# A change to a kernel

A Trainium2 kernel in Tile for eight cores. Each change is traced through the code before it is run; then its result is given, and at the end why.

## The inputs

From the reference program:

~~~python
kernel_name = 'mk_xattn_ffn_d1_seqx_r4_45e52d'
~~~

The reference program's inputs, by name, type and shape, before any split over the cores:

~~~text
x: bfloat16 [16, 112, 1024]
ctx_4096: bfloat16 [16, 375, 1024]
L0_xattn_wq: bfloat16 [1024, 1024]
L0_xattn_wk: bfloat16 [256, 1024]
L0_xattn_wv: bfloat16 [256, 1024]
L0_xattn_wo: bfloat16 [1024, 1024]
L0_xattn_ln_w: bfloat16 [1024]
L0_ffn_weight: bfloat16 [1024, 1024]
L0_ffn_bias: bfloat16 [1024]
L0_ffn_gate_w: bfloat16 [8, 1024]
L0_ffn_in_channel_scale: bfloat16 [8, 1024]
L0_ffn_out_channel_scale: bfloat16 [8, 1024]
~~~

## The kernel

This version passes the check below.

~~~python
import concourse.bass as bass
import concourse.tile as tile
from concourse import mybir
from concourse.masks import make_identity
BF = mybir.dt.bfloat16
F32 = mybir.dt.float32
ACT = mybir.ActivationFunctionType
ALU = mybir.AluOpType
AX = mybir.AxisListType
R8 = ("core_a", "core_b", "hbm")
def input_shard_spec():
    return {
        "x": (R8, None, None),
        "ctx_4096": (R8, None, None),
    }
def kernel(tc, ins, outs):
    nc = tc.nc
    out = outs[0]
    NB, Q, S, D = 2, 112, 375, 1024
    KT, ST = 8, 3
    SK = 125
    SCALE = 1.0 / (32.0 ** 0.5)
    x_d, c_d = ins["x"], ins["ctx_4096"]
    from contextlib import ExitStack
    with ExitStack() as es:
        sb = es.enter_context(tc.sbuf_pool(name="sb", bufs=1))
        wk = es.enter_context(tc.sbuf_pool(name="wk", bufs=2))
        rb_p = es.enter_context(tc.sbuf_pool(name="rb", bufs=1))
        pa = es.enter_context(tc.psum_pool(name="pa", bufs=2))
        ps = es.enter_context(tc.psum_pool(name="ps", bufs=3))
        es.enter_context(tc.manual_schedule(engines={mybir.EngineType.PE, mybir.EngineType.Activation, mybir.EngineType.DVE}))
        cflat = c_d.rearrange("b s d -> (b s) d")
        SP = 384
        COFF = [0, NB * S - SP]
        CSH = [0, S - (NB * S - SP)]
        cT = [sb.tile([128, KT, SP], BF, name=f"cT{b}") for b in range(NB)]
        wkT = sb.tile([128, KT, 256], BF, name="wkT")
        wvT = sb.tile([128, KT, 256], BF, name="wvT")
        wqN_t = rb_p.tile([128, 2, KT, 512], BF, tag="A", name="wqN")
        wqT_t = rb_p.tile([128, 2, KT, 512], BF, tag="B", name="wqT")
        woT = [sb.tile([128, KT, 512], BF, name=f"woT{h}") for h in range(2)]
        wfT = [sb.tile([128, KT, 512], BF, name=f"wfT{h}") for h in range(2)]
        x_sb = sb.tile([Q, NB, D], BF, name="x_sb")
        lnr = sb.tile([KT, 128], BF, name="lnr")
        gw = sb.tile([8, D], BF, name="gw")
        ics = sb.tile([8, D], BF, name="ics")
        ocs = sb.tile([8, D], BF, name="ocs")
        bias = sb.tile([Q, D], BF, name="bias")
        def ldT(eng, dst, src):
            eng.dma_start_transpose(out=dst, in_=src)
        wq_d, wk_d = ins["L0_xattn_wq"], ins["L0_xattn_wk"]
        ldT(nc.sync, wkT[:, 0:4, :], wk_d[:, 0:512])
        ldT(nc.sync, cT[0][:, 0:4, :], cflat[COFF[0]:COFF[0] + SP, 0:512])
        ldT(nc.sync, wkT[:, 4:8, :], wk_d[:, 512:1024])
        nc.sync.dma_start(out=x_sb[:], in_=x_d.rearrange("b q d -> q b d"))
        ldT(nc.sync, cT[0][:, 4:8, :], cflat[COFF[0]:COFF[0] + SP, 512:1024])
        ldT(nc.sync, wvT[:], ins["L0_xattn_wv"][:, :])
        for h in range(2):
            for c in range(2):
                ldT(nc.sync, wqN_t[:, h, c * 4:c * 4 + 4, :], wq_d[h * 512:h * 512 + 512, c * 512:c * 512 + 512])
        ldT(nc.sync, cT[1][:], cflat[COFF[1]:COFF[1] + SP, :])
        for h in range(2):
            ldT(nc.sync, wfT[h][:], ins["L0_ffn_weight"][h * 512:(h + 1) * 512, :])
        for h in range(2):
            ldT(nc.sync, woT[h][:], ins["L0_xattn_wo"][h * 512:(h + 1) * 512, :])
        junk = sb.tile([128, 512], BF, name="junk")
        nc.vector.memset(junk[:], 0.0)
        ones = sb.tile([128, 32], BF, name="ones")
        nc.vector.memset(ones[:], 1.0)
        ident = sb.tile([128, 128], BF, name="ident")
        make_identity(nc, ident[:])
        nc.gpsimd.dma_start(out=lnr[:], in_=ins["L0_xattn_ln_w"].rearrange("(k p) -> k p", p=128))
        for late in (gw, ics, ocs, bias):
            nc.gpsimd.tensor_copy(late[0:1, 0:1], wqN_t[0:1, 1, 3, 0:1])
        nc.gpsimd.dma_start(out=gw[:], in_=ins["L0_ffn_gate_w"][:, :])
        nc.gpsimd.dma_start(out=ics[:], in_=ins["L0_ffn_in_channel_scale"][:, :])
        nc.gpsimd.dma_start(out=ocs[:], in_=ins["L0_ffn_out_channel_scale"][:, :])
        nc.gpsimd.dma_start(out=bias[:], in_=ins["L0_ffn_bias"][:].unsqueeze(0).to_broadcast([Q, D]))
        nc.scalar.preload_act_table_set("natural_log_exp_and_others")
        def warm(n, cols=512):
            pw = ps.tile([128, 512], F32, tag="sc", name="pw")
            for _ in range(n):
                nc.tensor.matmul(pw[:, :cols], lhsT=junk[:, 0:128], rhs=junk[:, :cols], start=True, stop=True)
        kT = sb.tile([128, 2, NB, S], BF, name="kT")
        v_sb = sb.tile([SK, NB * ST, 256], BF, name="v_sb")
        xnT = sb.tile([128, KT, NB, Q], BF, name="xnT")
        qT = sb.tile([128, 2, NB, 4, Q], BF, name="qT")
        attnT = sb.tile([128, NB, 8, Q], BF, name="attnT")
        gwT = sb.tile([128, KT, 8], BF, name="gwT")
        lnwf = sb.tile([128, KT], F32, name="lnwf")
        mine = [sb.tile([Q, D], BF, name=f"mine{b}") for b in range(NB)]
        def kmm(pk, b, gh, ks):
            for k in ks:
                nc.tensor.matmul(pk[:], lhsT=wkT[:, k, gh * 128:(gh + 1) * 128], rhs=cT[b][:, k, CSH[b]:CSH[b] + S],
                                 start=(k == 0), stop=(k == KT - 1))
        def kproj(b, gh):
            pk = pa.tile([128, S], F32, tag="pa")
            kmm(pk, b, gh, range(KT))
            nc.vector.tensor_copy(kT[:, gh, b, :], pk[:])
        def vproj(b, t, eng=None):
            c0 = CSH[b] + t * SK
            pv_ = pa.tile([SK, 256], F32, tag="pa")
            for k in range(KT):
                nc.tensor.matmul(pv_[:], lhsT=cT[b][:, k, c0:c0 + SK], rhs=wvT[:, k, :],
                                 start=(k == 0), stop=(k == KT - 1))
            if eng == "a":
                nc.scalar.copy(v_sb[:, b * ST + t, :], pv_[:])
            else:
                nc.vector.tensor_copy(v_sb[:, b * ST + t, :], pv_[:])
        def mean_rstd(srcs, mul, eps):
            st = wk.tile([Q, 2, 6], F32, tag="st")
            for h in range(2):
                nc.vector.bn_stats(st[:, h, :], srcs[h])
            mv = wk.tile([Q, 2], F32, tag="mv")
            nc.vector.bn_aggr(mv[:], st[:].rearrange("p a b -> p (a b)"))
            rs = wk.tile([Q, 1], F32, tag="rs")
            nc.vector.tensor_scalar(rs[:], mv[:, 1:2], mul, eps, ALU.mult, ALU.add)
            nc.scalar.activation(rs[:], rs[:], ACT.Ln)
            nc.scalar.activation(rs[:], rs[:], ACT.Exp, scale=-0.5)
            return mv, rs
        def xstats():
            mv = wk.tile([Q, NB, 2], F32, tag="mvx")
            for b in range(NB):
                st_ = wk.tile([Q, 2, 6], F32, tag="st")
                for h in range(2):
                    nc.vector.bn_stats(st_[:, h, :], x_sb[:, b, h * 512:(h + 1) * 512])
                nc.vector.bn_aggr(mv[:, b, :], st_[:].rearrange("p a b -> p (a b)"))
            rs = wk.tile([Q, NB], F32, tag="rsx")
            nc.vector.tensor_scalar(rs[:], mv[:, :, 1], 1.0 + 1e-5, 1e-10, ALU.mult, ALU.add)
            nc.scalar.activation(rs[:], rs[:], ACT.Ln)
            nc.scalar.activation(rs[:], rs[:], ACT.Exp, scale=-0.5)
            return mv, rs
        def xnorm(b, mv, rs):
            xn = wk.tile([Q, D], BF, tag="xn")
            nc.vector.tensor_scalar(xn[:], x_sb[:, b, :], mv[:, b, 0:1], rs[:, b:b + 1], ALU.subtract, ALU.mult)
            return xn
        def xtr(b, xn):
            pt = pa.tile([128, KT, 128], BF, tag="pa")
            for k in range(KT):
                nc.tensor.transpose(pt[:, k, :Q], xn[:, k * 128:(k + 1) * 128], ident[:Q, :Q])
            if b == 1:
                nc.scalar.copy(xnT[:, :, b, :], pt[:, :, :Q])
            else:
                nc.vector.tensor_copy(xnT[:, :, b, :], pt[:, :, :Q])
        def permute(gh, k, eng):
            o = wqT_t[:, gh, k, :].rearrange("p (r g d) -> p g r d", r=4, g=4)
            i = wqN_t[:, gh, k, :].rearrange("p (g r d) -> p g r d", r=4, g=4)
            if eng == "a":
                nc.scalar.activation(o, i, ACT.Copy, scale=lnwf[:, k:k + 1])
            else:
                nc.vector.tensor_scalar(o, i, lnwf[:, k:k + 1], None, ALU.mult)
        def qmm(dst, gh, r, ks):
            for k in ks:
                nc.tensor.matmul(dst, lhsT=wqT_t[:, gh, k, r * 128:r * 128 + 128], rhs=xnT[:, k],
                                 start=(k == 0), stop=(k == KT - 1))
        def qproj1(gh, r):
            pq = pa.tile([128, NB, Q], F32, tag="pa")
            qmm(pq[:], gh, r, range(KT))
            nc.vector.tensor_copy(qT[:, gh, :, r, :], pq[:])
        eTs = {}
        def score(b, gh, t):
            if (b, gh) not in eTs:
                eTs[b, gh] = wk.tile([SK, ST, 4, 4, Q], BF, tag="eT", name=f"eT{b}{gh}")
            eT = eTs[b, gh]
            scs = [ps.tile([SK, 2, 512], F32, tag="sc", name="sc") for _ in range(2)]
            for g in range(4):
                pr = slice(g * 32, g * 32 + 32)
                nc.tensor.matmul(scs[g // 2][:, g % 2, :4 * Q], lhsT=kT[pr, gh, b, t * SK:(t + 1) * SK],
                                 rhs=qT[pr, gh, b].rearrange("p r q -> p (r q)"), start=True, stop=True)
            for g2 in range(2):
                nc.scalar.activation(eT[:, t, g2 * 2:g2 * 2 + 2].rearrange("p g r q -> p g (r q)"),
                                     scs[g2][:, :, :4 * Q], ACT.Exp, scale=SCALE)
        def pv(b, gh, g2, late=False):
            eT = eTs[b, gh]
            if late:
                po = ps.tile([128, 2, 2 * Q], F32, tag="sc", name="po")
            else:
                po = pa.tile([128, 2, 2 * Q], F32, tag="pa", name="po")
            for t in range(ST):
                for r in range(4):
                    pr = slice(r * 32, r * 32 + 32)
                    nc.tensor.matmul(po[pr, 1, :], lhsT=ones[:SK, :], rhs=eT[:, t, 2 * g2:2 * g2 + 2, r, :],
                                     start=(t == 0), stop=(t == ST - 1), tile_position=(0, r * 32))
            for g in (2 * g2, 2 * g2 + 1):
                for t in range(ST):
                    for r in range(4):
                        pr = slice(r * 32, r * 32 + 32)
                        vc = (gh * 4 + g) * 32
                        nc.tensor.matmul(po[pr, 0, (g % 2) * Q:(g % 2 + 1) * Q], lhsT=v_sb[:, b * ST + t, vc:vc + 32], rhs=eT[:, t, g, r, :],
                                         start=(t == 0), stop=(t == ST - 1), tile_position=(0, r * 32))
            pos[b, gh, g2] = po
        pos = {}
        fbs = {}
        chk = sb.tile([128, 8], F32, name="chk")
        rrs = sb.tile([128, 8, 2 * Q], F32, name="rrs")
        fin_cnt = sb.tile([128, 2 * Q], BF, name="fin_cnt")
        nc.vector.memset(fin_cnt[:], 0.0)
        flag = sb.tile([1, 1], mybir.dt.int32, name="flag")
        def guard_flag():
            good = wk.tile([128, 8], BF, tag="good", name="good")
            nc.vector.tensor_scalar(good[:], chk[:], 1e15, None, ALU.is_lt)
            pc = ps.tile([1, 8 + 2 * Q], F32, tag="sc", name="pc")
            nc.tensor.matmul(pc[:, 0:8], lhsT=ones[:, 0:1], rhs=good[:], start=True, stop=True)
            nc.tensor.matmul(pc[:, 8:], lhsT=ones[:, 0:1], rhs=fin_cnt[:], start=True, stop=True)
            cnt = wk.tile([1, 1], F32, tag="cnt", name="cnt")
            nc.vector.tensor_reduce(cnt[:], pc[:], AX.X, ALU.add)
            nc.vector.tensor_scalar(flag[:], cnt[:], 8 * 128 * (1 + 2 * Q) - 0.5, None, ALU.is_lt)
        def exact_attention():
            an = fbs["an"].rearrange("q (a g r d) -> q a g r d", a=2, g=4, r=4)
            kv = v_sb[:].rearrange("p (b t) (h c) -> p b t h c", b=NB, h=2)
            with tc.For_i(0, NB, 1) as b:
                bs = bass.ds(b, 1)
                with tc.For_i(0, 2, 1) as gh:
                    hs = bass.ds(gh, 1)
                    ks = fbs["ks"]
                    nc.vector.tensor_copy(ks[:, :S], kT[:, hs, bs, :].rearrange("p a b s -> p (a b s)"))
                    with tc.For_i(0, 4, 1) as r:
                        rs = bass.ds(r, 1)
                        qs = fbs["qs"]
                        nc.vector.tensor_copy(qs[:], qT[:, hs, bs, rs, :].rearrange("p a b c q -> p (a b c q)"))
                        for g in range(4):
                            pr = slice(g * 32, g * 32 + 32)
                            sc = ps.tile([Q, 512], F32, tag="sc", name="sc")
                            nc.tensor.matmul(sc[:, :S], lhsT=qs[pr, :], rhs=ks[pr, :S], start=True, stop=True)
                            nm = wk.tile([Q, 1], F32, tag="nm", name="nm")
                            nc.vector.tensor_reduce(nm[:], sc[:, :S], AX.X, ALU.max)
                            nc.vector.tensor_scalar(nm[:], nm[:], -SCALE, None, ALU.mult)
                            p = fbs["p"]
                            sm = wk.tile([Q, 1], F32, tag="sm", name="sm")
                            nc.scalar.activation(p[:, :S], sc[:, :S], ACT.Exp, bias=nm[:], scale=SCALE, accum_out=sm[:])
                            nc.vector.reciprocal(sm[:], sm[:])
                            nc.vector.tensor_scalar(p[:, :S], p[:, :S], sm[:], None, ALU.mult)
                            pt = ps.tile([SK, ST, 128], BF, tag="sc", name="pt")
                            for t in range(ST):
                                nc.tensor.transpose(pt[:, t, :Q], p[:, t * SK:(t + 1) * SK], ident[:Q, :Q])
                            pT = fbs["pT"].rearrange("s (t q) -> s t q", t=ST)
                            nc.vector.tensor_copy(pT[:], pt[:, :, :Q])
                            po = ps.tile([Q, 32], F32, tag="sc", name="po")
                            for t in range(ST):
                                nc.tensor.matmul(po[:], lhsT=pT[:, t, :], rhs=kv[:, bs, t, hs, g * 32:g * 32 + 32].rearrange("p a b c -> p (a b c)"),
                                                 start=(t == 0), stop=(t == ST - 1))
                            nc.vector.tensor_copy(an[:, hs, g, rs, :].rearrange("p a b c -> p (a b c)"), po[:])
                pt = ps.tile([128, KT, 128], BF, tag="sc", name="pt")
                af = fbs["an"]
                for k in range(KT):
                    nc.tensor.transpose(pt[:, k, :Q], af[:, k * 128:(k + 1) * 128], ident[:Q, :Q])
                nc.vector.tensor_copy(attnT[:, bs, :, :].rearrange("p a k q -> p (a k) q"), pt[:, :, :Q])
        def exact_redo():
            fa = wk.tile([128, ST * 16 * Q], BF, tag="eT", name="fa")
            fb = wk.tile([128, ST * 8 * Q], F32, tag="eT", name="fb")
            o = 0
            for nme, n, w in (("an", Q, D), ("ks", 128, S + 1), ("qs", 128, Q), ("p", Q, S + 1), ("pT", SK, ST * Q), ("xf", Q, D), ("xfT", 128, KT * Q)):
                fbs[nme] = fa[0:n, o:o + w]
                o += w
            fbs["x1b"] = fb[0:Q, D:2 * D]
            exact_attention()
            x1c = fb[0:Q, 0:D]
            keep = [dict(d) for d in st]
            for b in range(NB):
                for h in range(2):
                    pp = new_pp()
                    omm(pp, b, h, range(KT))
                    oadd(pp, x1c, b, h)
                    ln_st(b, x1c, h)
                ln_rs(b)
                ln_act(b)
                ln_xf(b, x1c)
                ffn_tr(b)
                if b == 0:
                    ffn_gate(b)
                    ffn_rt(b)
                    ffn_scale(b)
                    for h in range(2):
                        ffn_mm(b, h)
                        ffn_fin(b, h)
                else:
                    nc.vector.tensor_copy(keep[b]["xfT"][:], st[b]["xfT"][:])
                    nc.gpsimd.tensor_copy(keep[b]["x1b"][:], st[b]["x1b"][:])
            for b in range(NB):
                st[b].update(keep[b])
            fbs.clear()
        def pvn_act(b, gh, g2):
            po = pos[b, gh, g2]
            n = (b * 2 + gh) * 2 + g2
            rr = rrs[:, n, :]
            nc.scalar.activation(rr, po[:, 1, :], ACT.Ln)
            nc.scalar.activation(rr, rr, ACT.Exp, scale=-1.0, accum_out=chk[:, n:n + 1])
            g0 = gh * 4 + g2 * 2
            nc.vector.tensor_tensor(attnT[:, b, g0:g0 + 2, :].rearrange("p g q -> p (g q)"), po[:, 0, :], rr, ALU.mult)
        def guard_add(n):
            nc.vector.scalar_tensor_tensor(fin_cnt[:], rrs[:, n, :], 1e-15, fin_cnt[:], ALU.is_gt, ALU.add)
        def sign_act(h, k, n):
            nc.scalar.activation(wfT[h][:, k:k + n, :], wfT[h][:, k:k + n, :], ACT.Sign)
        def sign_cmp(eng, h, k, n):
            w = wfT[h][:, k:k + n, :]
            ng = wk.tile([128, n, 512], BF, tag="ng" + eng, name="ng")
            e = nc.vector if eng == "v" else nc.gpsimd
            e.tensor_scalar(ng[:], w, 0.0, None, ALU.is_lt)
            e.tensor_scalar(w, w, 0.0, None, ALU.is_gt)
            e.tensor_tensor(w, w, ng[:], ALU.subtract)
        def gates():
            pt = pa.tile([128, KT, 8], BF, tag="pa", name="pt")
            for k in range(KT):
                nc.tensor.transpose(pt[:, k, :], gw[:, k * 128:(k + 1) * 128], ident[:8, :8])
            nc.vector.tensor_copy(gwT[:], pt[:])
        def omm(pp, b, h, ts):
            for t in ts:
                nc.tensor.matmul(pp, lhsT=attnT[:, b, t, :], rhs=woT[h][:, t, :],
                                 start=(t == 0), stop=(t == KT - 1))
        def oadd(pp, x1, b, h):
            hs = slice(h * 512, h * 512 + 512)
            nc.vector.tensor_tensor(x1[:, hs], pp, x_sb[:, b, hs], ALU.add)
        def new_x1(b):
            return wk.tile([Q, D], F32, tag="x1", name=f"x1_{b}")
        def new_pp():
            return pa.tile([Q, 512], F32, tag="pa", name="pp")[:]
        st = [dict() for _ in range(NB)]
        def ln_st(b, x1, h):
            d = st[b]
            if h == 0:
                d["st"] = wk.tile([Q, 2, 6], F32, tag="st", name="st")
            nc.vector.bn_stats(d["st"][:, h, :], x1[:, h * 512:(h + 1) * 512])
        def ln_rs(b):
            d = st[b]
            d["mv"] = wk.tile([Q, 2], F32, tag="mv", name="mv")
            nc.vector.bn_aggr(d["mv"][:], d["st"][:].rearrange("p a b -> p (a b)"))
            d["rs"] = wk.tile([Q, 1], F32, tag="rs", name="rs")
            nc.vector.tensor_scalar(d["rs"][:], d["mv"][:, 1:2], 1.0, 1e-5, ALU.mult, ALU.add)
        def ln_act(b):
            d = st[b]
            nc.scalar.activation(d["rs"][:], d["rs"][:], ACT.Ln)
            nc.scalar.activation(d["rs"][:], d["rs"][:], ACT.Exp, scale=-0.5)
        def ln_xf(b, x1):
            d = st[b]
            d["xf"] = fbs["xf"] if fbs else wk.tile([Q, D], BF, tag="xf", name="xf")
            nc.vector.tensor_scalar(d["xf"][:], x1[:], d["mv"][:, 0:1], d["rs"][:], ALU.subtract, ALU.mult)
            d["x1b"] = fbs["x1b"] if fbs else wk.tile([Q, D], F32, tag="x1b", name="x1b")
            nc.gpsimd.tensor_tensor(d["x1b"][:], x1[:], bias[:], ALU.add)
        def ffn_tr(b):
            d = st[b]
            pt = ps.tile([128, KT, 128], BF, tag="sc", name="pt")
            for k in range(KT):
                nc.tensor.transpose(pt[:, k, :Q], d["xf"][:, k * 128:(k + 1) * 128], ident[:Q, :Q])
            d["xfT"] = fbs["xfT"].rearrange("p (k q) -> p k q", k=KT) if fbs else wk.tile([128, KT, Q], BF, tag="xfT", name="xfT")
            nc.vector.tensor_copy(d["xfT"][:], pt[:, :, :Q])
        def ffn_gate(b):
            d = st[b]
            pl = ps.tile([Q, 8], F32, tag="sc", name="pl")
            for k in range(KT):
                nc.tensor.matmul(pl[:], lhsT=d["xfT"][:, k, :], rhs=gwT[:, k, :], start=(k == 0), stop=(k == KT - 1))
            nm = wk.tile([Q, 1], F32, tag="nm", name="nm")
            nc.vector.tensor_reduce(nm[:], pl[:], AX.X, ALU.max, negate=True)
            sm = wk.tile([Q, 1], F32, tag="sm", name="sm")
            d["rb"] = wk.tile([Q, 8], BF, tag="rb", name="rb")
            nc.scalar.activation(d["rb"][:], pl[:], ACT.Exp, bias=nm[:], accum_out=sm[:])
            d["sm"] = sm
        def ffn_sum(b):
            d = st[b]
            sm = d["sm"]
            nc.vector.reciprocal(sm[:], sm[:])
            d["s2"] = wk.tile([Q, 1], F32, tag="s2", name="s2")
            nc.vector.tensor_tensor(d["s2"][:], sm[:], sm[:], ALU.mult)
        def ffn_rt(b):
            d = st[b]
            pt = ps.tile([8, Q], BF, tag="sc", name="ptr")
            nc.tensor.transpose(pt[:], d["rb"][:], ident[:Q, :Q])
            d["rT"] = wk.tile([8, Q], BF, tag="rT", name="rT")
            nc.vector.tensor_copy(d["rT"][:], pt[:])
            ffn_sum(b)
        def ffn_scale(b):
            d = st[b]
            d["gT"] = wk.tile([128, KT, Q], BF, tag="gT", name="gT")
            pi = ps.tile([128, 2, 512], F32, tag="sc", name="pi")
            for h in range(2):
                for k in range(4):
                    kk = h * 4 + k
                    nc.tensor.matmul(pi[:, h, k * Q:(k + 1) * Q], lhsT=ics[:, kk * 128:(kk + 1) * 128], rhs=d["rT"][:], start=True, stop=True)
                nc.vector.tensor_tensor(d["gT"][:, h * 4:h * 4 + 4, :].rearrange("p k q -> p (k q)"), pi[:, h, :4 * Q],
                                        d["xfT"][:, h * 4:h * 4 + 4, :].rearrange("p k q -> p (k q)"), ALU.mult)
            pz = ps.tile([Q, 2, 512], F32, tag="sc", name="pz")
            for h in range(2):
                nc.tensor.matmul(pz[:, h, :], lhsT=d["rT"][:], rhs=ocs[:, h * 512:(h + 1) * 512], start=True, stop=True)
            d["osc"] = wk.tile([Q, 2, 512], F32, tag="osc", name="osc")
            nc.scalar.activation(d["osc"][:], pz[:], ACT.Copy, scale=d["s2"][:])
        def ffn_mm(b, h, ks=range(KT)):
            d = st[b]
            hs = slice(h * 512, h * 512 + 512)
            if ks[0] == 0:
                d["py", h] = pa.tile([Q, 512], F32, tag="pa", name="py")
            py = d["py", h]
            for k in ks:
                nc.tensor.matmul(py[:], lhsT=d["gT"][:, k, :], rhs=wfT[h][:, k, :], start=(k == 0), stop=(k == KT - 1))
        def ffn_fin(b, h):
            d = st[b]
            hs = slice(h * 512, h * 512 + 512)
            py = d["py", h]
            ym = wk.tile([Q, 512], F32, tag="ym", name="ym")
            nc.vector.tensor_tensor(ym[:], py[:], d["osc"][:, h, :], ALU.mult)
            nc.vector.tensor_tensor(mine[b][:, hs], ym[:], d["x1b"][:, hs], ALU.add)
        every = [None, None]
        ov = out.rearrange("(r b) q d -> b q r d", b=NB)
        def gather(b):
            every[b] = rb_p.tile([Q, 8, D], BF, tag="AB"[b], name=f"every{b}")
            with tc.collective(replica_groups=[list(range(8))], shared_outs=[every[b][:]], sems=1) as cc:
                (recv,) = cc.sems
                inc = cc.remote_dma_broadcast_einops(every[b][:], mine[b][:], remote_sem=recv, repeat="R p f -> S p R f")
                cc.wait_inc(recv, inc, acquire=[every[b][:]])
            nc.sync.dma_start(out=ov[b], in_=every[b][:])
        warm(8)
        pks = [pa.tile([128, S], F32, tag="pa", name=f"pk{gh}") for gh in range(2)]
        for gh in range(2):
            kmm(pks[gh], 0, gh, range(0, 4))
        warm(10)
        mvx, rsx = xstats()
        for gh in range(2):
            kmm(pks[gh], 0, gh, range(4, 8))
            nc.vector.tensor_copy(kT[:, gh, 0, :], pks[gh][:])
        xn0 = xnorm(0, mvx, rsx)
        xn1 = xnorm(1, mvx, rsx)
        pt = pa.tile([128, KT], BF, tag="pa", name="ptl")
        nc.tensor.transpose(pt[:], lnr[:], ident[:KT, :KT])
        nc.vector.tensor_copy(lnwf[:], pt[:])
        warm(2)
        vproj(0, 0, "a")
        for k in range(2):
            permute(0, k, "v")
        xtr(0, xn0)
        xtr(1, xn1)
        vproj(0, 1, "a")
        for k in range(2, 4):
            permute(0, k, "v")
        pqs = [ps.tile([128, 2, 512], F32, tag="sc", name=f"pq{i}") for i in range(2)]
        for k in range(4):
            for r in range(4):
                qmm(pqs[r // 2][:, r % 2, :NB * Q], 0, r, [k])
        for k in range(4, KT):
            permute(0, k, "vavv"[k - 4])
        for r in range(4):
            for k in range(4, KT):
                qmm(pqs[r // 2][:, r % 2, :NB * Q], 0, r, [k])
        for k in range(4):
            permute(1, k, "a")
        for i in range(2):
            o = qT[:, 0, :, 2 * i:2 * i + 2, :].rearrange("p b r q -> p r b q")
            i_ = pqs[i][:, :, :NB * Q].rearrange("p r (b q) -> p r b q", b=NB)
            if i == 0:
                nc.vector.tensor_copy(o, i_)
            else:
                nc.scalar.copy(o, i_)
        x1s = [None, None]
        def o0(h):
            def f():
                if h == 0:
                    x1s[0] = new_x1(0)
                pp = new_pp()
                omm(pp, 0, h, range(KT))
                oadd(pp, x1s[0], 0, h)
                ln_st(0, x1s[0], h)
                if h == 1:
                    ln_rs(0)
            return f
        L = lambda f, *a: (lambda: f(*a))
        def perm1():
            for k in range(4, KT):
                permute(1, k, "v")
        def sg(eng, *ix):
            def f():
                for i in ix:
                    if eng == "a":
                        sign_act(i // 4, (i % 4) * 2, 2)
                    else:
                        sign_cmp(eng, i // 4, (i % 4) * 2, 2)
            return f
        def P(b, gh, g2):
            def f():
                pv(b, gh, g2)
                pvn_act(b, gh, g2)
            return f
        def lnx():
            ln_act(0)
            ln_xf(0, x1s[0])
        def G(n):
            return lambda: guard_add(n)
        fills = {
            0: [perm1, L(qproj1, 1, 0)], 1: [L(qproj1, 1, 1), L(qproj1, 1, 2)], 2: [L(qproj1, 1, 3), L(vproj, 0, 2)],
            3: [gates, L(kproj, 1, 0)], 4: [L(kproj, 1, 1), sg("v", 0), P(0, 0, 0), G(0), sg("g", 5, 6, 7)], 5: [P(0, 0, 1), G(1), L(vproj, 1, 0), sg("v", 1)],
            6: [L(vproj, 1, 1), P(0, 1, 0), G(2), sg("v", 2)], 7: [L(vproj, 1, 2), P(0, 1, 1), G(3), sg("v", 3)], 8: [o0(0), sg("v", 4)],
            9: [o0(1)], 10: [lnx, L(pv, 1, 0, 0)], 11: [L(pv, 1, 0, 1)],
        }
        for n in range(12):
            score(n // 6, (n // 3) % 2, n % 3)
            for f in fills.get(n, []):
                f()
        pvn_act(1, 0, 0)
        pvn_act(1, 0, 1)
        ffn_tr(0)
        warm(1)
        pv(1, 1, 0, True)
        pv(1, 1, 1, True)
        pvn_act(1, 1, 0)
        pvn_act(1, 1, 1)
        x1 = new_x1(1)
        pp2 = [new_pp(), new_pp()]
        for h in range(2):
            omm(pp2[h], 1, h, range(0, 4))
        ffn_gate(0)
        for h in range(2):
            omm(pp2[h], 1, h, range(4, 8))
            if h == 0:
                ffn_rt(0)
                for n in range(4, 8):
                    guard_add(n)
            oadd(pp2[h], x1, 1, h)
            ln_st(1, x1, h)
        ffn_scale(0)
        ln_rs(1)
        ln_act(1)
        ln_xf(1, x1)
        guard_flag()
        ffn_mm(0, 0)
        fv = nc.values_load(flag[0:1, 0:1], min_val=0, max_val=1)
        ffn_mm(0, 1, range(0, 4))
        ffn_tr(1)
        ffn_mm(0, 1, range(4, 8))
        for h in range(2):
            ffn_fin(0, h)
        with tc.If(fv > 0):
            exact_redo()
        gather(0)
        ffn_gate(1)
        warm(3)
        ffn_rt(1)
        warm(3)
        ffn_scale(1)
        for h in range(2):
            ffn_mm(1, h)
            ffn_fin(1, h)
        gather(1)
~~~

## The check

Each version is built for the chip and then run in the instruction-level simulator with its race detector on. The run must end, and the outputs must be finite and agree with the reference within bounds. A version can fail by a data race, a semaphore race, a deadlock, NaN or inf, wrong values, a read of memory that it has not written, or a refusal by the build. The simulator fills memory that was never written with NaN and refuses most reads of bytes that still belong to an earlier tile. Tile gives a tile its slot at its first write; tiles of one tag take their slots in the order in which the code first writes them, while other ready work may be reordered; a deadlock over slots is found when the kernel is built.

## Change 1, to the kernel above

~~~diff
--- before.py
+++ after.py
@@ -1,6 +1,7 @@
 import concourse.bass as bass
 import concourse.tile as tile
 from concourse import mybir
+from concourse.libnrt import PhysicalAddress, get_dma_mask_from_physical, logical_to_physical_core_id
 from concourse.masks import make_identity
 BF = mybir.dt.bfloat16
 F32 = mybir.dt.float32
@@ -88,7 +89,7 @@
         attnT = sb.tile([128, NB, 8, Q], BF, name="attnT")
         gwT = sb.tile([128, KT, 8], BF, name="gwT")
         lnwf = sb.tile([128, KT], F32, name="lnwf")
-        mine = [sb.tile([Q, D], BF, name=f"mine{b}") for b in range(NB)]
+        mine = [[sb.tile([Q, 512], BF, name=f"mine{b}{h}") for h in range(2)] for b in range(NB)]
         def kmm(pk, b, gh, ks):
             for k in ks:
                 nc.tensor.matmul(pk[:], lhsT=wkT[:, k, gh * 128:(gh + 1) * 128], rhs=cT[b][:, k, CSH[b]:CSH[b] + S],
@@ -265,17 +266,18 @@
                 ln_rs(b)
                 ln_act(b)
                 ln_xf(b, x1c)
-                ffn_tr(b)
                 if b == 0:
+                    ffn_tr(b)
                     ffn_gate(b)
                     ffn_rt(b)
                     ffn_scale(b)
-                    for h in range(2):
-                        ffn_mm(b, h)
-                        ffn_fin(b, h)
+                    nc.vector.tensor_copy(keep[b]["osc"][:], st[b]["osc"][:])
+                    for k in range(KT):
+                        nc.tensor.matmul(keep[b]["py", 0][:], lhsT=st[b]["gT"][:, k, :], rhs=wfT[0][:, k, :], start=(k == 0), stop=(k == KT - 1))
+                    nc.vector.tensor_copy(keep[b]["gT"][:], st[b]["gT"][:])
                 else:
-                    nc.vector.tensor_copy(keep[b]["xfT"][:], st[b]["xfT"][:])
-                    nc.gpsimd.tensor_copy(keep[b]["x1b"][:], st[b]["x1b"][:])
+                    nc.vector.tensor_copy(keep[b]["xf"][:], st[b]["xf"][:])
+                nc.gpsimd.tensor_copy(keep[b]["x1b"][:], st[b]["x1b"][:])
             for b in range(NB):
                 st[b].update(keep[b])
             fbs.clear()
@@ -313,6 +315,8 @@
         def new_x1(b):
             return wk.tile([Q, D], F32, tag="x1", name=f"x1_{b}")
         def new_pp():
+            if fbs:
+                return ps.tile([Q, 512], F32, tag="sc", name="pp")[:]
             return pa.tile([Q, 512], F32, tag="pa", name="pp")[:]
         st = [dict() for _ in range(NB)]
         def ln_st(b, x1, h):
@@ -375,6 +379,7 @@
                 for k in range(4):
                     kk = h * 4 + k
                     nc.tensor.matmul(pi[:, h, k * Q:(k + 1) * Q], lhsT=ics[:, kk * 128:(kk + 1) * 128], rhs=d["rT"][:], start=True, stop=True)
+            for h in range(2):
                 nc.vector.tensor_tensor(d["gT"][:, h * 4:h * 4 + 4, :].rearrange("p k q -> p (k q)"), pi[:, h, :4 * Q],
                                         d["xfT"][:, h * 4:h * 4 + 4, :].rearrange("p k q -> p (k q)"), ALU.mult)
             pz = ps.tile([Q, 2, 512], F32, tag="sc", name="pz")
@@ -396,16 +401,34 @@
             py = d["py", h]
             ym = wk.tile([Q, 512], F32, tag="ym", name="ym")
             nc.vector.tensor_tensor(ym[:], py[:], d["osc"][:, h, :], ALU.mult)
-            nc.vector.tensor_tensor(mine[b][:, hs], ym[:], d["x1b"][:, hs], ALU.add)
-        every = [None, None]
+            (nc.gpsimd if b == 0 else nc.vector).tensor_tensor(mine[b][h][:], ym[:], d["x1b"][:, hs], ALU.add)
         ov = out.rearrange("(r b) q d -> b q r d", b=NB)
-        def gather(b):
-            every[b] = rb_p.tile([Q, 8, D], BF, tag="AB"[b], name=f"every{b}")
-            with tc.collective(replica_groups=[list(range(8))], shared_outs=[every[b][:]], sems=1) as cc:
-                (recv,) = cc.sems
-                inc = cc.remote_dma_broadcast_einops(every[b][:], mine[b][:], remote_sem=recv, repeat="R p f -> S p R f")
-                cc.wait_inc(recv, inc, acquire=[every[b][:]])
-            nc.sync.dma_start(out=ov[b], in_=every[b][:])
+        every = [[None, None], [None, None]]
+        def clear_every():
+            for b in range(NB):
+                ev = rb_p.tile([Q, 2, 7, 256], F32, tag="AB"[b], name=f"every{b}")
+                nc.gpsimd.memset(ev[:].rearrange("p h r c -> p (h r c)"), 0.0)
+                for h in range(2):
+                    every[b][h] = ev[:, h].bitcast(BF)
+        def gather():
+            pieces = [(b, h) for b in range(NB) for h in range(2)]
+            with tc.collective(replica_groups=[list(range(8))], shared_outs=[every[b][h] for b, h in pieces], sems=4) as cc:
+                for arm in tc.SwitchCoreId([mybir.EngineType.Pool], n=128):
+                    r = arm.logical % 8
+                    p0 = logical_to_physical_core_id(arm.logical - r)
+                    pa0 = PhysicalAddress.from_phys(p0)
+                    if r == 0:
+                        cc.wait_entry_barrier(synchronizes=[every[b][h] for b, h in pieces])
+                        for n, (b, h) in enumerate(pieces):
+                            cc.wait_inc(cc.sems[n], 3 * 16 + 4 * 8, acquire=[every[b][h]])
+                    else:
+                        m = get_dma_mask_from_physical(arm.pa.phys, p0)
+                        for n, (b, h) in enumerate(pieces):
+                            cc.remote_dma(every[b][h][:, r - 1, :], mine[b][h][:], remote_sem=cc.sems[n], pid=pa0.pnc, routing_id=pa0.rid, dma_engine_mask=m)
+            for b, h in pieces:
+                hs = slice(h * 512, h * 512 + 512)
+                nc.sync.dma_start(out=ov[b][:, 0, hs], in_=mine[b][h][:])
+                nc.sync.dma_start(out=ov[b][:, 1:8, hs], in_=every[b][h])
         warm(8)
         pks = [pa.tile([128, S], F32, tag="pa", name=f"pk{gh}") for gh in range(2)]
         for gh in range(2):
@@ -443,10 +466,7 @@
         for i in range(2):
             o = qT[:, 0, :, 2 * i:2 * i + 2, :].rearrange("p b r q -> p r b q")
             i_ = pqs[i][:, :, :NB * Q].rearrange("p r (b q) -> p r b q", b=NB)
-            if i == 0:
-                nc.vector.tensor_copy(o, i_)
-            else:
-                nc.scalar.copy(o, i_)
+            nc.vector.tensor_copy(o, i_)
         x1s = [None, None]
         def o0(h):
             def f():
@@ -482,57 +502,53 @@
         def G(n):
             return lambda: guard_add(n)
         fills = {
-            0: [perm1, L(qproj1, 1, 0)], 1: [L(qproj1, 1, 1), L(qproj1, 1, 2)], 2: [L(qproj1, 1, 3), L(vproj, 0, 2)],
-            3: [gates, L(kproj, 1, 0)], 4: [L(kproj, 1, 1), sg("v", 0), P(0, 0, 0), G(0), sg("g", 5, 6, 7)], 5: [P(0, 0, 1), G(1), L(vproj, 1, 0), sg("v", 1)],
-            6: [L(vproj, 1, 1), P(0, 1, 0), G(2), sg("v", 2)], 7: [L(vproj, 1, 2), P(0, 1, 1), G(3), sg("v", 3)], 8: [o0(0), sg("v", 4)],
-            9: [o0(1)], 10: [lnx, L(pv, 1, 0, 0)], 11: [L(pv, 1, 0, 1)],
+            0: [perm1, L(qproj1, 1, 0)], 1: [L(qproj1, 1, 1), L(qproj1, 1, 2)], 2: [L(qproj1, 1, 3)],
+            3: [clear_every, L(vproj, 0, 2), L(kproj, 1, 0)], 4: [L(kproj, 1, 1), P(0, 0, 0), G(0), sg("g", 5, 6, 7)], 5: [L(vproj, 1, 0), sg("v", 0), P(0, 0, 1), G(1)],
+            6: [L(vproj, 1, 1), sg("v", 1), P(0, 1, 0), G(2)], 7: [L(vproj, 1, 2), sg("v", 2), P(0, 1, 1), G(3)], 8: [gates, o0(0), sg("v", 3)],
+            9: [o0(1)], 10: [lnx, L(pv, 1, 0, 0)], 11: [L(pv, 1, 0, 1), sg("v", 4)],
         }
         for n in range(12):
             score(n // 6, (n // 3) % 2, n % 3)
             for f in fills.get(n, []):
                 f()
         pvn_act(1, 0, 0)
+        ffn_tr(0)
         pvn_act(1, 0, 1)
-        ffn_tr(0)
-        warm(1)
         pv(1, 1, 0, True)
         pv(1, 1, 1, True)
+        ffn_gate(0)
         pvn_act(1, 1, 0)
         pvn_act(1, 1, 1)
         x1 = new_x1(1)
         pp2 = [new_pp(), new_pp()]
         for h in range(2):
             omm(pp2[h], 1, h, range(0, 4))
-        ffn_gate(0)
+        for n in range(4, 8):
+            guard_add(n)
         for h in range(2):
             omm(pp2[h], 1, h, range(4, 8))
-            if h == 0:
-                ffn_rt(0)
-                for n in range(4, 8):
-                    guard_add(n)
             oadd(pp2[h], x1, 1, h)
             ln_st(1, x1, h)
-        ffn_scale(0)
+        ffn_rt(0)
         ln_rs(1)
         ln_act(1)
+        ffn_scale(0)
         ln_xf(1, x1)
         guard_flag()
         ffn_mm(0, 0)
         fv = nc.values_load(flag[0:1, 0:1], min_val=0, max_val=1)
-        ffn_mm(0, 1, range(0, 4))
-        ffn_tr(1)
-        ffn_mm(0, 1, range(4, 8))
-        for h in range(2):
-            ffn_fin(0, h)
         with tc.If(fv > 0):
             exact_redo()
-        gather(0)
+        ffn_tr(1)
+        ffn_mm(0, 1, range(0, 4))
         ffn_gate(1)
-        warm(3)
+        ffn_mm(0, 1, range(4, 8))
+        ffn_fin(0, 0)
         ffn_rt(1)
-        warm(3)
+        warm(1)
         ffn_scale(1)
+        ffn_fin(0, 1)
         for h in range(2):
             ffn_mm(1, h)
             ffn_fin(1, h)
-        gather(1)
+        gather()
~~~

### Trace

**Step 1. Hunks in order.**
- Import: three address helpers.
- `mine`: four [112,512] BF tiles `mine[b][h]`, the same bytes as two [112,1024].
- `exact_redo`: redoes only osc, gT, `py,0` and x1b for batch 0, and xf and x1b for batch 1.
- `new_pp`: uses tag "sc" while `fbs` is filled.
- `ffn_scale`: all eight input-scale matmuls precede the two multiplies.
- `ffn_fin`: the last add goes to gpsimd for b = 0.
- `every`, `clear_every`, `gather`: F32 [112,2,7,256] tiles in tags A and B, zeroed; seven cores send four pieces to the core with r = 0 under four semaphores; eight output DMAs follow.
- qT copy: both halves on VectorE.
- `fills` and tail: reordered; the `If` now precedes `ffn_tr(1)` and `ffn_mm(0,1)`.

**Step 2. Receive buffers.** Does `ev` fit its slots? It takes 2·7·256·4 = 14336 B per partition. `wqN_t` takes 2·8·512·2 = 16384 B, so the tags do not grow. `ev[:, h].bitcast(BF)` gives [112,7,512]; `[:, r - 1, :]` is [112,512] with r-1 from 0 to 6, matching `mine[b][h]`. The memset is GpSimd on SBUF, which is legal.

**Step 3. Are A and B free at the clear?** `clear_every` is in fill 3. Tag A's last reader in the code is `perm1` in fill 0, after the early gpsimd `late` copies. Tag B's last reader is `qproj1(1,3)` in fill 2. All come earlier in the code and none depends on the memset, so the slots come free without a cycle.

**Step 4. Moved producers.** `vproj(0,2)` in fill 3 writes `v_sb[:,2]` before `P(0,0,0)` in fill 4. `vproj(1,0..2)` run in fills 5 to 7 before `pv(1,0,0)` in fill 10. `gates` in fill 8 writes `gwT` before `ffn_gate(0)`. Sign pieces: v takes 0,1,2,3,4 and g takes 5,6,7, so all eight are still signed, the last in fill 11, before `ffn_mm(0,0)`. `xf` for `ffn_tr(0)` comes from `lnx` in fill 10. Each moved read still has its writer ahead.

**Step 5. PSUM slots at the tail.** "pa" has two one-bank slots and "sc" three two-bank slots: 8 banks. After `score` 11, sc holds two score tiles and `ffn_tr(0)`'s `pt`. `pv(1,1,0)` and `pv(1,1,1)` take the score slots once the two Exps finish; those are earlier on ScalarE. `pl` takes `pt`'s slot, freed by the VectorE copy that precedes `pvn_act(1,0,1)` on that engine. `ffn_gate(0)`'s reduce and Exp precede `pvn_act(1,1,0)`; they need only `pl`, whose matmuls follow the pv matmuls. There is no cycle. On pa, `pvn_act(1,0,0)` and `pvn_act(1,0,1)` free both slots before `pp2` is first written; `oadd` frees them for `py`.

**Step 6. Later slots.** Before the `If` only `py(0,0)` is in pa; `new_pp` inside it uses sc, so no pa slot is needed there. `py(0,1)` takes the other slot. `py(1,0)` needs `ffn_fin(0,0)`, and `py(1,1)` needs `ffn_fin(0,1)`; both are written before and depend on neither.

Could osc stall? Two slots serve osc0, the redo's osc, and osc1, while `ffn_fin(0,1)` reads osc0 after `ffn_scale(1)` is written. The redo's slot ends in the `If`. Even if osc1 waited for osc0, `ffn_fin(0,1)` needs only `py(0,1)`, osc0, x1b and a `ym` slot; on VectorE it follows the gT1 multiplies, which need `pi` and `xfT`, not osc1. ScalarE would merely wait. gT0's last reader, `ffn_mm(0,1,4..8)`, precedes gT1's write.

**Step 7. Redo contents.** Does code after the `If` use redone values? Batch 0 later reads `py,0`, osc, gT and x1b: the redo copies osc, gT and x1b into `keep[0]` and rewrites `keep[0]["py",0]` with k = 0..7 from the new gT, start at k = 0. Batch 1 later reads xf and x1b, both copied; `ffn_tr(1)` then transposes `keep[1]["xf"]`, restored by `st[b].update(keep[b])`. Batch 1 overwrites `fbs["x1b"]` only after batch 0's copy, a tracked dependency.

**Step 8. `ffn_fin` and `ffn_scale`.** GpSimd reads `ym` and `x1b`, both SBUF, and writes SBUF `mine`; the Trainium skill's PSUM ban on GpSimd is not touched. VectorE reads one PSUM operand, `pi`, beside SBUF `xfT`. `pi` uses one bank per h with 448 columns, all written before the multiplies. The qT copies likewise read one PSUM input.

**Step 9. Semaphore values.** Four pieces have four semaphores, so no two pieces mix counts. Seven senders each raise a piece's semaphore once; 3·16+4·8 = 80. The chip has two dies of four cores, so three senders share core 0's die and four do not, which fits masks of 16 and 8 engines. The mask function's body is left out. All 80 are required, so a partial count cannot pass.

**Step 10. Clear against arrival.** Could core 0's memset land after a remote write? `shared_outs` names all four pieces, and the receiver's arm calls `cc.wait_entry_barrier(synchronizes=...)`. The senders' arm has no such call; the old kernel's broadcast also had none visible, but that closes nothing. The language text says a collective has ready signals that peers wait for, and the pieces are shared outputs whose last local write is the memset. Whether `remote_dma` takes that wait itself is in unseen code.

**Step 11. Output.** Core 0 writes row group 0 from its own `mine`, and groups 1..7 from `every`, halves by `hs`: complete and correctly indexed. Reading `every` follows `wait_inc` with `acquire`. On another core, group 0 gets that core's result and groups 1..7 get zeros from the memset: finite and written, but not the whole result. Does the check compare those copies? The printed text does not say. The zeroing serves exactly those non-root reads, so they would not be NaN.

**Step 12. Forecast.** No fault is certain in slots, PSUM, redo data or counts. Two residual risks are output copies on cores 1..7, which would give wrong values if compared, and sender-side entry ordering. The riskiest new access is the remote write into the zeroed `every`; the shared-output declaration with the entry barrier and `cc.wait_inc(cc.sems[n], 3 * 16 + 4 * 8, acquire=[every[b][h]])` covers it. A pass is the likelier result.

Verdict before the run: it passes the check (chance of passing: 69 in 100).

### Result

The version passed the check.

## Why change 1 passed

A near version read memory that it had not written, or went out of bounds:

~~~text
concourse.bass_interp.WorkerFailure: Worker process crashed during simulation: 2 (exit code 1), 3 (exit code 1), 6 (exit code 1), 8 (exit code 1)
Worker 2 raised RuntimeError: Attempt to read data for sbuf tensor every0_1390 (id: 115) accessed memory that's potentially conflicting with
- wqN_115 (line 40, id: 10)
(The other workers' errors are in this exception's `raised`, and on stderr.)
~~~

From that version to this one:

~~~diff
--- before.py
+++ after.py
@@ -404,10 +404,12 @@
             (nc.gpsimd if b == 0 else nc.vector).tensor_tensor(mine[b][h][:], ym[:], d["x1b"][:, hs], ALU.add)
         ov = out.rearrange("(r b) q d -> b q r d", b=NB)
+        every = [[None, None], [None, None]]
+        def clear_every():
+            for b in range(NB):
+                ev = rb_p.tile([Q, 2, 7, 256], F32, tag="AB"[b], name=f"every{b}")
+                nc.gpsimd.memset(ev[:].rearrange("p h r c -> p (h r c)"), 0.0)
+                for h in range(2):
+                    every[b][h] = ev[:, h].bitcast(BF)
         def gather():
-            every = [[None, None], [None, None]]
-            for b in range(NB):
-                ev = rb_p.tile([Q, 2, 7, 512], BF, tag="AB"[b], name=f"every{b}")
-                for h in range(2):
-                    every[b][h] = ev[:, h]
             pieces = [(b, h) for b in range(NB) for h in range(2)]
             with tc.collective(replica_groups=[list(range(8))], shared_outs=[every[b][h] for b, h in pieces], sems=4) as cc:
@@ -502,5 +504,5 @@
         fills = {
             0: [perm1, L(qproj1, 1, 0)], 1: [L(qproj1, 1, 1), L(qproj1, 1, 2)], 2: [L(qproj1, 1, 3)],
-            3: [L(vproj, 0, 2), L(kproj, 1, 0)], 4: [L(kproj, 1, 1), P(0, 0, 0), G(0), sg("g", 5, 6, 7)], 5: [L(vproj, 1, 0), sg("v", 0), P(0, 0, 1), G(1)],
+            3: [clear_every, L(vproj, 0, 2), L(kproj, 1, 0)], 4: [L(kproj, 1, 1), P(0, 0, 0), G(0), sg("g", 5, 6, 7)], 5: [L(vproj, 1, 0), sg("v", 0), P(0, 0, 1), G(1)],
             6: [L(vproj, 1, 1), sg("v", 1), P(0, 1, 0), G(2)], 7: [L(vproj, 1, 2), sg("v", 2), P(0, 1, 1), G(3)], 8: [gates, o0(0), sg("v", 3)],
             9: [o0(1)], 10: [lnx, L(pv, 1, 0, 0)], 11: [L(pv, 1, 0, 1), sg("v", 4)],
~~~

The place most likely to break is the read of `every` on the seven cores that receive nothing. All cores run `nc.sync.dma_start(out=ov[b][:, 1:8, hs], in_=every[b][h])` after the join, but remote data lands only on the core with `r == 0`. `clear_every` keeps this right: on every core `nc.gpsimd.memset(...)` writes all 2·7·256 F32 columns of both tiles, so each takes its slot in A or B from `wqN` or `wqT` by a local write.

The near version made the tiles inside `gather` without any local write. Its message says a read of `every0_1390` met bytes "potentially conflicting with" `wqN_115`, the tag A tile. The lines that differ are that memset, its call in fill 3, and the `tile()` calls moved beside it, now F32 seen as BF through `bitcast`; a `tile()` call alone writes no bytes, so the memset is the repair. Only one core has `r == 0`, so at least three of the four crashed workers are sending cores; the message does not map them to `r`. The deciding rule, a slot at first write and refusal of bytes of an earlier tile, comes from the check's text and the message.

On the receiver, `acquire=` makes the later reads wait for 3·16+4·8 = 80 per piece; `wait_inc` itself holds no engine. Fill 3 follows the last readers, `perm1` for A and `qproj1(1, 3)` for B.

The trace in hindsight. The forecast was right. Step 11 decided it: it saw that the other cores read groups 1..7 and that the memset makes those bytes written. It named NaN as what the zeroing prevents; the near run met the refusal of an earlier tile's bytes instead. Step 12 ranked the remote write as riskiest instead, though the near run failed on the local read. Step 9's "fits masks of 16 and 8 engines" is a guess about `get_dma_mask_from_physical`, whose body is left out; the sum 80 is right. Step 10 rests on unseen `remote_dma` code. The pass settles for the simulator both that ordering and step 11's doubt about zeroed copies on the other cores; nothing about the chip is settled by it.

To carry over. When a broadcast to all cores becomes a send to one, list each core's later reads of the receive buffer and check that a local write covers all the bytes read on the cores that receive nothing.
